# A change to a kernel

A Trainium2 kernel in raw Bass. Each change is traced through the code before it is run; then its result is given, and at the end why.

## The inputs

From the reference program:

~~~python
kernel_name = 'mk_adaln_d1_jaxref_r4_58890e'
_drawn_inputs = setup_inputs
def setup_inputs(seed: int=0):
    np.random.seed(seed)
    _w = jnp.asarray
    def _L0_attn_setup():
        import jax, jax.numpy as jnp
        import numpy as np
        B, T, EMB, HEADS = (4, 512, 256, 16)
        CHUNK = EMB // HEADS
        key = jax.random.key(seed)
        kx, kq, kk, kv, ku = jax.random.split(key, 5)
        s = CHUNK ** (-0.5)
        return {'x': jax.random.normal(kx, (B, T, EMB), jnp.float32), 'Wq': jax.random.normal(kq, (CHUNK, CHUNK), jnp.float32) * s, 'Wk': jax.random.normal(kk, (CHUNK, CHUNK), jnp.float32) * s, 'Wv': jax.random.normal(kv, (CHUNK, CHUNK), jnp.float32) * s, 'Wu': jax.random.normal(ku, (EMB, EMB), jnp.float32) * EMB ** (-0.5), 'bu': jnp.zeros((EMB,), jnp.float32)}
    _L0_attn_in = _L0_attn_setup()
    def _L0_ffn_setup():
        import jax, jax.numpy as jnp
        import numpy as np
        E = 16
        K = 4
        NG = 4
        TG = 2
        SCALE = 2.5
        NORM_TOPK = True
        H = 256
        I = 128
        SH_I = I * 2
        B, S = (2, 512)
        key = jax.random.key(seed)
        ks = jax.random.split(key, 9)
        def w(k, shape, fan_in):
            return jax.random.normal(k, shape, jnp.float32) * (1.0 / np.sqrt(fan_in))
        return {'hidden_states': jax.random.normal(ks[0], (B, S, H), jnp.float32), 'gate_w': w(ks[1], (E, H), H), 'gate_bias': jnp.zeros((E,), jnp.float32), 'Wg': w(ks[2], (E, I, H), H), 'Wu': w(ks[3], (E, I, H), H), 'Wd': w(ks[4], (E, H, I), I), 'Ws_g': w(ks[5], (SH_I, H), H), 'Ws_u': w(ks[6], (SH_I, H), H), 'Ws_d': w(ks[7], (H, SH_I), SH_I)}
    _L0_ffn_in = _L0_ffn_setup()
    _L0_c = _w((lambda *s: np.random.randn(*s).astype(np.float32) * 0.05)(1, 256))
    _L0_wmod = _w((lambda *s: np.random.randn(*s).astype(np.float32) * 0.05)(256, 6 * 256) * 256 ** (-0.5))
    _d = {'L0_attn_x': _L0_attn_in['x'], 'L0_attn_Wq': _L0_attn_in['Wq'], 'L0_attn_Wk': _L0_attn_in['Wk'], 'L0_attn_Wv': _L0_attn_in['Wv'], 'L0_attn_Wu': _L0_attn_in['Wu'], 'L0_attn_bu': _L0_attn_in['bu'], 'L0_ffn_gate_w': _L0_ffn_in['gate_w'], 'L0_ffn_gate_bias': _L0_ffn_in['gate_bias'], 'L0_ffn_Wg': _L0_ffn_in['Wg'], 'L0_ffn_Wu': _L0_ffn_in['Wu'], 'L0_ffn_Wd': _L0_ffn_in['Wd'], 'L0_ffn_Ws_g': _L0_ffn_in['Ws_g'], 'L0_ffn_Ws_u': _L0_ffn_in['Ws_u'], 'L0_ffn_Ws_d': _L0_ffn_in['Ws_d'], 'L0_c': _L0_c, 'L0_wmod': _L0_wmod}
    _x0 = _d['L0_attn_x']
    _d['L0_attn_x'] = jax.random.normal(jax.random.fold_in(jax.random.key(seed), 1), (1, 4096, 256), dtype=_x0.dtype)
    del _x0
    return _d
def setup_inputs(seed=0):
    import zlib
    import numpy as np
    out = dict(_drawn_inputs(seed))
    spreads = {'L0_attn_bu': (0.0, 0.1), 'L0_ffn_gate_bias': (0.0, 0.1)}
    factors = {}
    for name, (base, spread) in spreads.items():
        noise = np.random.default_rng([zlib.crc32(name.encode()), seed]).standard_normal(out[name].shape)
        drawn = base * np.exp(spread * noise) if base else spread * noise
        out[name] = jnp.asarray(drawn.astype(out[name].dtype))
    for name, factor in factors.items():
        out[name] = (out[name] * factor).astype(out[name].dtype)
    return out
~~~

## The kernel

This version passes the check below. Parts that the changes do not touch are left out, as marked.

~~~python
from contextlib import ExitStack
import concourse.bass as bass
from concourse import mybir
F32 = mybir.dt.float32
F32R = mybir.dt.float32r
BF16 = mybir.dt.bfloat16
ALU = mybir.AluOpType
ACT = mybir.ActivationFunctionType
AX_X = mybir.AxisListType.X
P = 128
T = 4096
D = 256
H = 16
C = D // H
NS = D // P
NT = T // P
BW = 512
NB = T // BW
TPB = BW // P
# ... lines 20 to 27 left out
E = 16
# ... lines 29 to 32 left out
I = 128
U = E + 2
WU = 2 * NS * I + D
# ... lines 36 to 40 left out
def prepare(nc, t, d):
    with ExitStack() as ctx:
        def sb(name, shape, dt):
            return ctx.enter_context(nc.sbuf_tensor(name, shape, dt))
        def sem(name):
            return ctx.enter_context(nc.semaphore(name))
        QKR = 4
        wmod = sb("wmod", [P, NS, 6 * D], F32)
# ... lines 49 to 53 left out
        hT = t["h2"]
        xn = sb("xn", [P, 2, TPB, D], F32)
        stats = sb("stats", [P, NT, 6], F32)
        mv = sb("mv", [P, NT, 2], F32)
        ve = sb("ve", [P, NT], F32)
        rstd = sb("rstd", [P, NT], F32)
        half = sb("half", [P, NT], F32)
        grow = sb("grow", [1, 2 * D], F32)
        gtmp = sb("gtmp", [1, 3, D], F32)
        burow = sb("burow", [1, D], F32)
# ... lines 64 to 67 left out
        tp = [ctx.enter_context(nc.psum_tensor(f"tp{i}", [P, BW], F32)) for i in range(2)]
        qk = [ctx.enter_context(nc.psum_tensor(f"qk{i}", [P, BW], F32)) for i in range(QKR)]
        modp = ctx.enter_context(nc.psum_tensor("modp", [P, BW], F32))
# ... lines 71 to 76 left out
        s_grow, s_bc, s_ve, s_rstd, s_xn = sem("ga_row"), sem("ga_bcast"), sem("ve"), sem("rstd"), sem("xn")
        s_tp, s_hT, s_wbd = sem("transposed"), sem("hT_ready"), sem("wbd_ready")
        s_qk, s_p1, s_r, s_p2, s_p3 = sem("qk_psum"), sem("part1"), sem("rest"), sem("part2"), sem("part3")
        GT = NT // 4
        chunks = [(b, s, w) for b in range(NB) for s in range(NS) for w in range(2)]
        with nc.Block() as block:
            @block.sync
            def _(sp):
# ... lines 85 to 91 left out
                for which in ("qs", "ks"):
                    for k in range(3):
                        sp.dma_start(d[which][k, D:HPAD * C, :], t["qst"][0][0:C, :]).then_inc(s_zero, 16)
# ... lines 95 to 102 left out
            def _(pool):
# ... lines 104 to 110 left out
                link(pool.memset(t["identf"][:, :], 0.0))
                link(pool.affine_select(out=t["identf"][:, :], in_=t["identf"][:, :], compare_op=ALU.not_equal,
# ... lines 113 to 125 left out
                link(pool.memset(t["v"][:, :, D:HPAD * C], 0.0))
# ... lines 127 to 147 left out
            def _(dve):
# ... lines 149 to 154 left out
                link(dve.tensor_copy(t["identb"][:, :], t["identf"][:, :]))
                link(dve.tensor_tensor(t["sel"][:, :], t["identf"][:, 0:32], t["identf"][:, 32:64], ALU.add))
                link(dve.tensor_tensor(t["sel"][:, :], t["sel"][:, :], t["identf"][:, 64:96], ALU.add))
                link(dve.tensor_tensor(t["sel"][:, :], t["sel"][:, :], t["identf"][:, 96:128], ALU.add))
                dve.wait_ge(s_wr, 16 * 3 * P // C)
                scale = float(D) ** -0.25
# ... lines 161 to 172 left out
                def gates():
                    floor_gate(t["mod"][:, 10:12], gbt)
                    link(dve.tensor_copy(t["gb"][:, :], gbt[:, 0, :]))
                    link(dve.tensor_copy(gtmp[:, 0, :], modp[0:1, 16:16 + D]))
                    floor_gate(gtmp[:, 0, :], gtmp)
                    link(dve.tensor_copy(grow[:, 0:D], gtmp[:, 0, :]))
                    dve.wait_ge(s_bu, 16)
                    dve.tensor_tensor(grow[:, D:2 * D], gtmp[:, 0, :], burow[:, :], ALU.mult).then_inc(s_mod, 1)
# ... lines 181 to 187 left out
                def statistics(g):
# ... lines 189 to 193 left out
                    for i in ts:
                        ins = dve.bn_aggr(mv[:, i, :], stats[:, i, :])
                    link(ins)
                    dve.tensor_scalar(ve[:, ts[0]:ts[-1] + 1], mv[:, ts[0]:ts[-1] + 1, 1], EPS, None,
                                      ALU.add).then_inc(s_ve, 1)
                def normalised(b):
                    dve.wait_ge(s_rstd, b // 2 + 1)
                    if b >= 2:
                        dve.wait_ge(s_tp, NS * (b - 1))
                    for i in range(TPB * b, TPB * (b + 1)):
                        dve.tensor_scalar(xn[:, b % 2, i % TPB, :], t["x"][:, i, :], mv[:, i, 0:1], rstd[:, i:i + 1],
                                          ALU.subtract, ALU.mult).then_inc(s_xn, 1)
# ... lines 206 to 214 left out
                normalised(0)
                statistics(1)
                normalised(1)
                gates()
                for b in range(NB):
                    if b % 2 == 0 and b // 2 + 2 < 4:
                        statistics(b // 2 + 2)
                    if b + 2 < NB:
                        normalised(b + 2)
# ... lines 224 to 227 left out
            def _(act):
# ... lines 229 to 235 left out
                def modulated(b):
                    for s in range(NS):
                        act.wait_ge(s_tp, NS * b + s + 1)
                        act.activation(hT[:, b, s, :], tp[s][:, :], ACT.Identity,
                                       scale=t["mod"][:, 2 + s:3 + s], bias=t["mod"][:, s:s + 1]).then_inc(s_hT, 1)
                def part2(c):
                    i = c % QKR
                    act.wait_ge(s_r, c + 1)
                    act.activation(parts[:, i, 1, :], rest[:, i, :], ACT.Copy).then_inc(s_p2, 1)
                modulated(0)
                for c, (b, s, w) in enumerate(chunks):
                    i = c % QKR
                    if c % 4 == 0 and b + 1 < NB:
                        modulated(b + 1)
# ... lines 250 to 252 left out
                    act.activation(parts[:, i, 0, :], qk[i][:, :], ACT.Copy).then_inc(s_p1, 1)
# ... lines 254 to 257 left out
            def _(pe):
# ... lines 259 to 264 left out
                for s in range(NS):
                    ins = pe.matmul(modp[0:1, 16:16 + D], scol[:, s:s + 1], wmod[:, s, 2 * D:3 * D],
# ... lines 267 to 270 left out
                def turn(b):
                    pe.wait_ge(s_xn, TPB * (b + 1))
                    for s in range(NS):
                        if b:
                            pe.wait_ge(s_hT, NS * (b - 1) + s + 1)
                        for i in range(TPB):
                            ins = pe.transpose(tp[s][:, i * P:(i + 1) * P],
                                               xn[:, b % 2, i, s * P:(s + 1) * P], t["identf"][:, :])
                        ins.then_inc(s_tp, 1)
                turn(0)
                for c, (b, s, w) in enumerate(chunks):
                    if c % 4 == 0:
                        if b + 1 < NB:
                            turn(b + 1)
# ... lines 285 to 292 left out
UNITS = [(slot, j, k) for slot in (0, 1) for j in range(NB) for k in range(TPB * (j + 1))]
# ... lines 294 to 302 left out
def schedule():
    ahead = [job for j in range(LEAD) for job in tile_jobs(0, j)]
    pair = [job for slot, j in [(0, j) for j in range(LEAD, NB)] + [(1, j) for j in range(NB)] +
# ... lines 306 to 319 left out
    for i, job in enumerate(ahead):
        maxima(job, -MT_LAG)
        if i % 3 == 2 and i // 3 < NT // 2:
            events.append(("VP", i // 3))
    assert len(ahead) // 3 >= NT // 2
# ... lines 325 to 328 left out
    for s in range(NU + WRAP):
# ... lines 330 to 341 left out
        if k == TPB * NB - 1:
# ... lines 343 to 366 left out
    def wait(self, name, mark=None):
# ... lines 368 to 380 left out
def attend(nc, t, d):
    with ExitStack() as ctx:
        def sb(name, shape, dt):
            return ctx.enter_context(nc.sbuf_tensor(name, shape, dt))
        NP = 8
        prob = sb("prob", [P, NP, BW], F32)
        mx = sb("mx", [P, M_SLOTS, TPB, NB // SW], F32)
# ... lines 388 to 393 left out
        S = [ctx.enter_context(nc.psum_tensor(f"S{i}", [P, SW * BW], F32)) for i in range(S_SLOTS)]
        ST = [ctx.enter_context(nc.psum_tensor(f"ST{i}", [P, BW], F32)) for i in range(ST_SLOTS)]
        O = ctx.enter_context(nc.psum_tensor("O", [P, BW], F32))
        M = ctx.enter_context(nc.psum_tensor("M", [P, BW], F32))
# ... lines 398 to 400 left out
        q = {n: ctx.enter_context(nc.semaphore("at_" + n)) for n in names}
        s_vp, s_vc = ctx.enter_context(nc.semaphore("vp_full")), ctx.enter_context(nc.semaphore("v_copied"))
        qst, kst, vpad = t["qst"], t["kst"], t["vpad"]
        prologue, turn = schedule()
        def run(eng, section, over=()):
# ... lines 406 to 413 left out
            with eng.Fori(0, H // 2) as pair:
                part(turn, pair * 2)
# ... lines 416 to 424 left out
        with nc.Block() as block:
# ... lines 426 to 437 left out
            def _(pe):
                read = []
                mrow = {}
                def section(events, led, _):
# ... lines 442 to 444 left out
                    for kind, e in events:
# ... lines 446 to 464 left out
                        elif kind == "VP":
                            if e >= ST_SLOTS:
                                pe.wait_ge(s_vc, e - ST_SLOTS + 1)
                            for i in range(2):
                                n = 2 * e + i
                                for s in range(NS):
                                    ins = pe.matmul(ST[e % ST_SLOTS][:, i * D + s * P:i * D + (s + 1) * P],
                                                    t["h2"][:, n // TPB, s, n % TPB * P:(n % TPB + 1) * P],
# ... lines 473 to 485 left out
                        elif kind == "ST":
# ... lines 487 to 489 left out
                            if s == 0:
                                pe.wait_ge(s_vc, NT // 2)
# ... lines 492 to 535 left out
            def _(act):
                def vcopy(slot, head):
                    act.activation(vpad[slot][:, :, 0:C], t["v"][:, :, bass.ds(head * C, C)],
                                   ACT.Copy).then_inc(q["v_full"], 1)
                def section(events, led, h):
                    for kind, e in events:
                        if kind == "VP":
                            act.wait_ge(s_vp, e + 1)
                            act.activation(t["v"][:, 2 * e:2 * e + 2, 0:D],
                                           ST[e % ST_SLOTS][:, :].rearrange("p (a n) -> p a n", a=2),
                                           ACT.Copy).then_inc(s_vc, 1)
                        elif kind == "MT":
# ... lines 548 to 550 left out
                            act.activation(qst[slot][ROWS:SROWS, j * BW:(j + 1) * BW], M[ROWS:SROWS, :],
                                           ACT.Copy).then_inc(q["m_copied"], 1)
# ... lines 553 to 563 left out
                        elif kind == "OD":
# ... lines 565 to 567 left out
                            act.activation(od[0:rows, j % 2, :], O[0:rows, :], ACT.Copy).then_inc(q["od_done"], 1)
                        elif kind == "V":
                            if events is prologue:
                                act.wait_ge(s_vc, NT // 2)
# ... lines 572 to 574 left out
                        elif kind == "FREE":
                            act.activation(tok[:, 0:1], t["mod"][0:1, 0:1], ACT.Copy).then_inc(q["heads_free"], 1)
# ... lines 577 to 593 left out
                            dve.tensor_reduce(mq[:, j % M_SLOTS, :], mx[:, j % M_SLOTS, :, 0:c + 1], AX_X,
                                              ALU.max).then_inc(q["m_full"], 1)
                        elif kind == "YO":
                            slot, j = e
                            led.raised("y_full")
                            led.wait("y_full")
                            y = M[:, 0:32 * TPB].rearrange("p (a c) -> p a c", c=32)
                            dve.reciprocal(rl[:, j % 2, :], y[:, :, C]).then_inc(q["y_chain"], 1)
                            led.raised("y_chain")
                            led.wait("y_chain")
                            dve.tensor_tensor(
                                t["y"][:, TPB * j:TPB * j + TPB, bass.ds((h + slot) * C, C)], y[:, :, 0:C],
                                rl[:, j % 2, :].unsqueeze(2).broadcast_to([P, TPB, C]),
                                ALU.mult).then_inc(q["y_done"], 1)
                run(dve, section)
            @block.gpsimd
            def _(pool):
                def section(events, led, h):
                    for kind, e in events:
                        if kind == "X":
                            x = t["x"][:, bass.ds(h * 2 + e, 1), :].rearrange("p a n -> p (a n)")
                            pool.tensor_tensor(x, x, t["gab"][:, D:2 * D], ALU.add)
                        elif kind == "S" and e[2]:
                            j = e[1][1] % M_SLOTS
                            led.raised("m_full")
                            led.wait("m_full")
                            pool.tensor_scalar(nm[:, j, :], mq[:, j, :], -1.0, None,
                                               ALU.mult).then_inc(q["s_last_read"], 1)
                            pool.tensor_scalar(mt[:, j, :, 0], mq[:, j, :], -1.0, None,
                                               ALU.mult).then_inc(q["pool_chain"], 1)
                            led.raised("pool_chain")
                            led.wait("pool_chain")
                            pool.tensor_tensor(mt[:, j, :, 1], nm[:, j, :], mt[:, j, :, 0],
                                               ALU.subtract).then_inc(q["mt_full"], 1)
                run(pool, section)
def project(nc, t, d):
    with ExitStack() as ctx:
        def sb(name, shape, dt):
            return ctx.enter_context(nc.sbuf_tensor(name, shape, dt))
        def sem(name):
            return ctx.enter_context(nc.semaphore(name))
        WR = 3
        QT = 2 * TPB
        cuts = [[u for u in range(U) if u * NB // U == b] for b in range(NB)]
        wraw = sb("wraw", [P, WR, WU], F32)
        wu = sb("wu", [P, NS, D], F32)
# ... lines 640 to 646 stand in the diff
        rstd = sb("rstd2", [P, 2, TPB], F32)
        half = sb("half2", [P, TPB], F32)
        sc = sb("sc", [P, NT, E], F32)
        sfc = sb("sfc", [P, QT, E], F32)
        left = sb("left", [P, QT, E], F32)
        gs = sb("gs", [P, QT, NG], F32)
        grank = sb("grank", [P, QT, NG], F32)
        gtmp = sb("gtmp2", [P, QT, NG], F32)
        top = sb("top", [P, QT, 8], F32)
        wsum = sb("wsum", [P, QT], F32)
        cwe = sb("cwe", [P, 4, P], F32)
        cwT = sb("cwT", [P, 4, P], F32)
# ... lines 659 to 666 stand in the diff
        s_tpy, s_yT, s_wus, s_pj, s_x1r = sem("tpy"), sem("yT_ready"), sem("wu_scaled"), sem("pj"), sem("x1_ready")
# ... lines 668 to 673 stand in the diff
                for u in range(U):
                    if u >= WR:
                        sp.wait_ge(s_cut, u - WR + 1)
                    sp.dma_start(wraw[:, u % WR, :], d["wcat"][u]).then_inc(s_w[u % WR], 16)
            @block.scalar
            def _(act):
                act.dma_start(wu[:, :, :], d["WuT"].rearrange("(s p) n -> p s n", p=P)).then_inc(s_wu, 16)
                act.dma_start(gwT[:, :, :], d["gwT"].rearrange("(s p) n -> p s n", p=P)).then_inc(s_gw, 16)
                act.dma_start(bias[:, :], d["gbias"].unsqueeze(0).broadcast_to([P, E])).then_inc(s_bias, 16)
                def turned(b):
                    if b >= 1:
                        act.wait_ge(s_pj, 2 * b)
                    for s in range(NS):
                        act.wait_ge(s_tpy, NS * b + s + 1)
                        act.activation(yT[:, s, :], tpy[s][:, :], ACT.Copy).then_inc(s_yT, 1)
# ... lines 689 to 709 stand in the diff
                                       scale=t["mod"][:, 8 + s:9 + s],
                                       bias=t["mod"][:, 6 + s:7 + s]).then_inc(s_h2, 1)
# ... lines 712 to 723 stand in the diff
            def _(pool):
                pool.memset(half[:, :], -0.5).then_inc(s_half, 1)
                pool.wait_ge(s_half, 1)
                for b in range(NB):
                    pool.wait_ge(s_ve, b + 1)
                    pool.tensor_tensor(rstd[:, b % 2, :], ve[:, b % 2, :], half[:, :], ALU.pow).then_inc(s_rstd, 1)
                    for u in cuts[b]:
                        pool.wait_ge(s_hi, u + 1)
                        pool.tensor_tensor(wlo[:, u, :], wraw[:, u % WR, :], whi[:, u, :],
                                           ALU.subtract).then_inc(s_cut, 1)
            @block.vector
            def _(dve):
                n = [0]
                def link(ins):
                    n[0] += 1
                    ins.then_inc(s_dve, 1)
                    dve.wait_ge(s_dve, n[0])
                dve.wait_ge(s_wu, 16)
                for s in range(NS):
                    dve.tensor_tensor(wu[:, s, :], wu[:, s, :], t["gab"][:, 0:D], ALU.mult).then_inc(s_wus, 1)
                def residual(b):
                    for i in range(2):
                        dve.wait_ge(s_pj, 2 * b + i + 1)
                        x = t["x"][:, TPB * b + 2 * i:TPB * b + 2 * i + 2, :]
                        dve.tensor_tensor(x, x, pj[i][:, :].rearrange("p (a n) -> p a n", a=2),
                                          ALU.add).then_inc(s_x1r, 1)
                    dve.wait_ge(s_x1r, 2 * b + 2)
                    for i in range(TPB):
                        ins = dve.bn_stats(stats[:, b % 2, i, :], t["x"][:, TPB * b + i, :])
                    link(ins)
                    for i in range(TPB):
                        ins = dve.bn_aggr(mv[:, b % 2, i, :], stats[:, b % 2, i, :])
                    link(ins)
# ... lines 757 to 765 stand in the diff
                    dve.wait_ge(s_sig, g + 1)
                    dve.wait_ge(s_bias, 16)
                    link(dve.tensor_tensor(sfc[:, :, :], score, bias[:, :].unsqueeze(1).broadcast_to([P, QT, E]),
                                           ALU.add))
                    g4 = sfc[:, :, :].rearrange("p t (g k) -> p t g k", k=E // NG)
                    pairs = [(a, b) for a in range(4) for b in range(a + 1, 4)]
                    for m, (a, b) in enumerate(pairs):
                        dst = gtmp if m else gs
                        link(dve.tensor_tensor(dst[:, :, :], g4[:, :, :, a], g4[:, :, :, b], ALU.add))
                        if m:
                            link(dve.tensor_tensor(gs[:, :, :], gs[:, :, :], gtmp[:, :, :], ALU.max))
                    for i in range(NG):
                        ins = dve.memset(grank[:, :, i:i + 1], float(NG - 1 - i))
                    link(ins)
                    for k in range(1, NG):
                        n = NG - k
                        link(dve.tensor_tensor(gtmp[:, :, 0:n], gs[:, :, 0:n], gs[:, :, k:NG], ALU.is_ge))
                        link(dve.tensor_tensor(grank[:, :, k:NG], grank[:, :, k:NG], gtmp[:, :, 0:n], ALU.add))
                        link(dve.tensor_tensor(grank[:, :, 0:n], grank[:, :, 0:n], gtmp[:, :, 0:n], ALU.subtract))
                    link(dve.tensor_scalar(gtmp[:, :, :], grank[:, :, :], float(TG) - 0.5, None, ALU.is_lt))
                    keep = gtmp[:, :, :].unsqueeze(3).broadcast_to([P, QT, NG, E // NG])
                    link(dve.tensor_tensor(g4, g4, keep, ALU.mult))
                    link(dve.tensor_scalar(gtmp[:, :, :], gtmp[:, :, :], -1.0, -MASKED, ALU.add, ALU.mult))
                    link(dve.tensor_tensor(g4, g4, keep, ALU.add))
                    for i in range(QT):
                        ins = dve.max(top[:, i, :], sfc[:, i, :])
                    link(ins)
                    link(dve.memset(top[:, :, TOPK:8], MASKED))
                    for i in range(QT):
                        ins = dve.match_replace(left[:, i, :], top[:, i, :], sfc[:, i, :], MASKED)
                    link(ins)
                    link(dve.tensor_tensor(left[:, :, :], sfc[:, :, :], left[:, :, :], ALU.is_gt))
                    link(dve.tensor_tensor(score, score, left[:, :, :], ALU.mult))
                    link(dve.tensor_reduce(wsum[:, :], score, AX_X, ALU.add))
                    link(dve.tensor_scalar(wsum[:, :], wsum[:, :], 1e-20, None, ALU.add))
                    link(dve.reciprocal(wsum[:, :], wsum[:, :]))
# ... lines 802 to 815 stand in the diff
                    for s in range(NS):
                        if b >= 1:
                            pe.wait_ge(s_yT, NS * (b - 1) + s + 1)
                        for i in range(TPB):
                            ins = pe.transpose(tpy[s][:, i * P:(i + 1) * P],
                                               t["y"][:, TPB * b + i, s * P:(s + 1) * P], t["identf"][:, :])
                        ins.then_inc(s_tpy, 1)
                def proj(b):
                    pe.wait_ge(s_yT, NS * (b + 1))
                    for i in range(TPB):
                        if b >= 1 and i % 2 == 0:
                            pe.wait_ge(s_x1r, 2 * (b - 1) + i // 2 + 1)
                        for s in range(NS):
                            ins = pe.matmul(pj[i // 2][:, (i % 2) * D:(i % 2 + 1) * D],
                                            yT[:, s, i * P:(i + 1) * P], wu[:, s, :],
                                            start=(s == 0), stop=(s == NS - 1))
                        if i % 2:
                            ins.then_inc(s_pj, 1)
                def normed(b):
                    pe.wait_ge(s_xn, TPB * (b + 1))
                    for s in range(NS):
# ... lines 837 to 873 stand in the diff
            return ctx.enter_context(nc.sbuf_tensor(name, shape, dt))
        whi, wlo, h2 = t["whi"], t["wlo"], t["h2"]
        HC = E // 4
        hhi = sb("hhi", [P, 2, NS, BW], F32R)
        hlo = sb("hlo", [P, 2, NS, BW], F32R)
        cwb = sb("cwb", [P, 2 * HC, BW], F32)
        sg = sb("sg", [P, 2, BW], F32)
        pr = sb("pr", [P, 2, BW], F32)
        ahi = sb("ahi", [P, 2, BW], F32R)
        alo = sb("alo", [P, 2, BW], F32R)
        x1 = sb("x1b", [P, 2, TPB * D], F32)
        tok = sb("tok4", [1, 2], F32)
        hg = [ctx.enter_context(nc.psum_tensor(f"hg{i}", [P, BW], F32)) for i in range(2)]
        hu = [ctx.enter_context(nc.psum_tensor(f"hu{i}", [P, BW], F32)) for i in range(2)]
        ya = [ctx.enter_context(nc.psum_tensor(f"ya{i}", [P, NS, BW], F32)) for i in range(2)]
        names = ("h_full", "h_free", "gu_full", "silu", "dve_chain", "pr_full", "ahi_done", "act_full", "y_full",
                 "z_add", "z_full", "zt_full", "out_full", "cw_free", "x1_in0", "x1_in1", "cw_in0", "cw_in1",
                 "out_done0", "out_done1")
        q = {n: ctx.enter_context(nc.semaphore("ex_" + n)) for n in names}
        z = sb("z", [P, NS, BW], F32)
        def settle(eng, counts):
            for n, c in counts:
                eng.wait_ge(q[n], c)
            eng.drain()
            for n, c in counts:
                eng.nop().then_inc(q[n], -c)
        seq = [(p, u) for p in range(2) for u in range(U)]
        NQ = len(seq)
        with nc.Block() as block:
            @block.sync
            def _(sp):
                sp.sem_inc(q["cw_free"], 2)
                with sp.Fori(0, NB // 2) as pair:
                    b = pair * 2
                    for p in range(2):
                        sp.dma_start(x1[:, p, :], d["x1"][bass.ds(b + p, 1), :, :].rearrange("a p n -> (a p) n")
                                     ).then_inc(q[f"x1_in{p}"], 16)
                        for k in range(4):
                            sp.wait_ge(q["cw_free"], 4 * p + k + 1)
                            src = d["cw"][bass.ds(pair, 1), k * HC:(k + 1) * HC, p * BW:(p + 1) * BW]
                            sp.dma_start(cwb[:, k % 2 * HC:(k % 2 + 1) * HC, :], src.broadcast_to([P, HC, BW])
                                         ).then_inc(q[f"cw_in{k % 2}"], 16)
                    for p in range(2):
                        sp.wait_ge(q["out_full"], p + 1)
                        dst = d["out"][bass.ds((b + p) * TPB, TPB), :, :].rearrange("a p n -> p a n")
                        sp.dma_start(dst, x1[:, p, :].rearrange("p (a n) -> p a n", a=TPB)
# ... lines 920 to 926 left out
            def _(pool):
                pool.sem_inc(q["h_free"], 2)
                with pool.Fori(0, NB // 2) as pair:
                    b = pair * 2
                    for p in range(2):
                        pool.wait_ge(q["h_free"], p + 1)
                        src = h2[:, bass.ds(b + p, 1), :, :].rearrange("p a s n -> p (a s) n")
# ... lines 934 to 939 left out
            def _(pe):
                def up(n):
# ... lines 942 to 944 left out
                    for k, bank in ((0, hg[n % 2]), (1, hu[n % 2])):
                        m = 0
                        for s in range(NS):
                            c0 = (k * NS + s) * I
                            for w, h in ((whi, hhi), (whi, hlo), (wlo, hhi)):
# ... lines 950 to 953 left out
                def down(n):
                    p, u = seq[n]
                    pe.wait_ge(q["act_full"], n + 1)
                    for s in range(NS):
                        c0 = 2 * NS * I + s * P
                        for m, (w, a) in enumerate(((whi, ahi), (whi, alo), (wlo, ahi))):
# ... lines 960 to 963 left out
                def back(p):
                    pe.wait_ge(q["z_full"], 2 * p + 2)
                    out = ya[p][:, :, :].rearrange("p s (i n) -> p (s i) n", n=D)
                    for i in range(TPB):
                        for s in range(NS):
                            ins = pe.transpose(out[:, i, s * P:(s + 1) * P], z[:, s, i * P:(i + 1) * P],
                                               t["identf"][:, :])
                    ins.then_inc(q["zt_full"], 1)
                with pe.Fori(0, NB // 2):
# ... lines 973 to 982 left out
            def _(act):
                def scaled(p):
                    for s in range(NS):
                        act.wait_ge(q["z_add"], 2 * p + s + 1)
                        act.activation(z[:, s, :], z[:, s, :], ACT.Copy, scale=t["gb"][:, s:s + 1]
                                       ).then_inc(q["z_full"], 1)
                def token(name):
                    act.activation(tok[:, 0:1], t["mod"][0:1, 0:1], ACT.Copy).then_inc(q[name], 1)
                def high(n):
                    act.wait_ge(q["pr_full"], n + 1)
                    act.activation(ahi[:, n % 2, :], pr[:, n % 2, :], ACT.Copy).then_inc(q["ahi_done"], 1)
                    if seq[n][1] < E and seq[n][1] % HC == HC - 1:
                        token("cw_free")
                with act.Fori(0, NB // 2):
                    for n in range(NQ):
# ... lines 998 to 1001 left out
                        high(n)
# ... lines 1003 to 1007 left out
            def _(dve):
                with dve.Fori(0, NB // 2) as pair:
                    b = pair * 2
                    chain = [0]
                    def summed(p):
                        dve.wait_ge(q["y_full"], p + 1)
                        for s in range(NS):
                            dve.tensor_tensor(z[:, s, :], ya[p][:, s, :],
                                              h2[:, bass.ds(b + p, 1), s, :].rearrange("p a n -> p (a n)"), ALU.add).then_inc(q["z_add"], 1)
# ... lines 1017 to 1021 left out
                    for n in range(NQ):
                        p, u = seq[n]
                        dve.wait_ge(q["silu"], n + 1)
                        if u < E:
# ... lines 1026 to 1047 left out
def build(nc, d):
    with ExitStack() as ctx:
        def sb(c, name, shape, dt):
            return c.enter_context(nc.sbuf_tensor(name, shape, dt))
        t = {}
        t["identf"] = sb(ctx, "identf", [P, P], F32)
        t["mod"] = sb(ctx, "mod", [P, 12], F32)
        t["gb"] = sb(ctx, "gb", [P, NS], F32)
        t["h2"] = sb(ctx, "h2", [P, NB, NS, BW], F32)
        t["y"] = t["h2"][:, :, :, :].rearrange("p b s n -> p (b s n)").rearrange("p (i n) -> p i n", n=D)
        with ExitStack() as mid:
            t["gab"] = sb(mid, "gab", [P, 2 * D], F32)
            t["x"] = sb(mid, "xres", [P, NT, D], F32)
            with ExitStack() as early:
# ... lines 1062 to 1066 left out
                t["v"] = sb(early, "v", [P, NT, HPAD * C], F32)
                t["vpad"] = [sb(early, f"vpad{i}", [P, NT, 32], F32) for i in range(2)]
# ... lines 1069 to 1072 left out
            for name in ("whi", "wlo"):
                t[name] = ctx.enter_context(nc.sbuf_tensor(name, [P, U, WU], F32R, side="right"))
            project(nc, t, d)
        experts(nc, t, d)
_OUT = ((1, T, D), "float32")
def kernel(**inputs):
# ... lines 1079 to 1082 left out
    def units(w, s):
        both = _np.concatenate([w, s.reshape(2, I, D)], axis=0)
        return both.transpose(0, 2, 1).reshape(U, NS, P, I).transpose(0, 2, 1, 3).reshape(U, P, NS * I)
    down = _np.concatenate([a["L0_ffn_Wd"].transpose(0, 2, 1), a["L0_ffn_Ws_d"].T.reshape(2, I, D)], axis=0)
    arrays = {
        "x": a["L0_attn_x"], "c": a["L0_c"], "wmod": a["L0_wmod"], "bu": a["L0_attn_bu"],
        "WqT": a["L0_attn_Wq"].T, "WkT": a["L0_attn_Wk"].T, "WvT": a["L0_attn_Wv"].T,
        "WuT": a["L0_attn_Wu"].T, "gwT": a["L0_ffn_gate_w"].T, "gbias": a["L0_ffn_gate_bias"],
# ... lines 1091 to 1099 left out
    d["x1"] = nc.dram_tensor("x1", [NB, P, TPB * D], F32).ap()
    d["cw"] = nc.dram_tensor("cw", [NB // 2, E, 2 * BW], F32).ap()
# ... lines 1102 to 1106 left out
~~~

## The check

Each version is built for the chip and then run in the instruction-level simulator with its race detector on. The run must end, and the outputs must be finite and agree with the reference within bounds. A version can fail by a data race, a semaphore race, a deadlock, NaN or inf, wrong values, a read of memory that it has not written, or a refusal by the build. The simulator fills memory that was never written with NaN and refuses most reads of bytes that still belong to an earlier tile.

## Change 1, to the kernel above

~~~diff
--- before.py
+++ after.py
@@ -640,7 +640,7 @@
         gwT = sb("gwT", [P, NS, E], F32)
         bias = sb("bias", [P, E], F32)
         yT = sb("yT", [P, NS, BW], F32)
-        xn = sb("xn2", [P, TPB, D], F32)
+        xn = sb("xn2", [P, 2, TPB, D], F32)
         stats = sb("stats2", [P, 2, TPB, 6], F32)
         mv = sb("mv2", [P, 2, TPB, 2], F32)
         ve = sb("ve2", [P, 2, TPB], F32)
@@ -659,8 +659,7 @@
         tpy = [ctx.enter_context(nc.psum_tensor(f"tpy{i}", [P, BW], F32)) for i in range(2)]
         pj = [ctx.enter_context(nc.psum_tensor(f"pj{i}", [P, BW], F32)) for i in range(2)]
         tpx = [ctx.enter_context(nc.psum_tensor(f"tpx{i}", [P, BW], F32)) for i in range(2)]
-        gl = ctx.enter_context(nc.psum_tensor("gl", [P, NT * E], F32))
-        tpc = ctx.enter_context(nc.psum_tensor("tpc", [P, 4 * P], F32))
+        gl = [ctx.enter_context(nc.psum_tensor(f"gl{i}", [P, 2, P], F32)) for i in range(2)]
         s_w = [sem(f"wraw_in{i}") for i in range(WR)]
         s_wu, s_gw, s_bias, s_x1, s_cwo = sem("wu_in"), sem("gw_in"), sem("bias_in"), sem("x1_out"), sem("cw_out")
         s_hi, s_dve, s_cut, s_half = sem("high_parts"), sem("dve_chain2"), sem("cut"), sem("half_ready")
@@ -668,6 +667,7 @@
         s_ve, s_rstd, s_xn, s_tpx, s_h2 = sem("ve_ready"), sem("rstd_ready"), sem("xn_ready"), sem("tpx"), sem("h2_ready")
         s_gl, s_sig, s_cw, s_tpc, s_cwT = sem("gl"), sem("sigmoid"), sem("cw_ready"), sem("tpc"), sem("cwT_ready")
         whi, wlo = t["whi"], t["wlo"]
+        STEPS = NB + 5
         with nc.Block() as block:
             @block.sync
             def _(sp):
@@ -689,21 +689,18 @@
                 def sigmoid(g):
                     act.wait_ge(s_gl, g + 1)
                     act.activation(sc[:, g * QT:(g + 1) * QT, :],
-                                   gl[:, g * P:(g + 1) * P].rearrange("p (a n) -> p a n", n=E),
+                                   gl[g % 2][:, 0, :].rearrange("p (a n) -> p a n", n=E),
                                    ACT.Sigmoid).then_inc(s_sig, 1)
                 def weights(g):
                     act.wait_ge(s_tpc, g + 1)
-                    act.activation(cwT[:, g, :], tpc[:, g * P:(g + 1) * P], ACT.Copy).then_inc(s_cwT, 1)
+                    act.activation(cwT[:, g, :], gl[g % 2][:, 1, :], ACT.Copy).then_inc(s_cwT, 1)
                     act.wait_ge(s_cwT, g + 1)
                     dst = d["cw"][g].rearrange("e (a k) -> (e a) k", k=P)
                     act.dma_start(dst, cwT[:, g, :]).then_inc(s_cwo, 16)
-                turned(0)
-                for b in range(NB):
-                    if b + 1 < NB:
-                        turned(b + 1)
-                    for u in cuts[b]:
-                        act.wait_ge(s_w[u % WR], 16 * (u // WR + 1))
-                        act.activation(whi[:, u, :], wraw[:, u % WR, :], ACT.Copy).then_inc(s_hi, 1)
+                def high(u):
+                    act.wait_ge(s_w[u % WR], 16 * (u // WR + 1))
+                    act.activation(whi[:, u, :], wraw[:, u % WR, :], ACT.Copy).then_inc(s_hi, 1)
+                def modulated(b):
                     for s in range(NS):
                         act.wait_ge(s_tpx, NS * b + s + 1)
                         act.activation(t["h2"][:, b, s, :], tpx[s][:, :], ACT.Identity,
@@ -712,12 +709,18 @@
                     act.wait_ge(s_x1r, 2 * (b + 1))
                     act.dma_start(d["x1"][b], t["x"][:, TPB * b:TPB * b + TPB, :].rearrange(
                         "p a n -> p (a n)")).then_inc(s_x1, 16)
-                    if b >= 2 and b % 2 == 0:
-                        sigmoid(b // 2 - 1)
-                    if b >= 3 and b % 2:
-                        weights((b - 3) // 2)
-                sigmoid(3)
-                weights(3)
+                for k in range(STEPS):
+                    if k < NB:
+                        turned(k)
+                    if 0 < k <= NB:
+                        for u in cuts[k - 1]:
+                            high(u)
+                    if 0 <= k - 3 < NB:
+                        modulated(k - 3)
+                    if k >= 5 and k % 2:
+                        sigmoid((k - 5) // 2)
+                    if k >= 6 and k % 2 == 0:
+                        weights((k - 6) // 2)
                 act.wait_ge(s_x1, 16 * NB)
                 act.wait_ge(s_cwo, 64)
             @block.gpsimd
@@ -757,9 +760,10 @@
                     dve.tensor_scalar(ve[:, b % 2, :], mv[:, b % 2, :, 1], EPS, None, ALU.add).then_inc(s_ve, 1)
                 def normalised(b):
                     dve.wait_ge(s_rstd, b + 1)
-                    dve.wait_ge(s_tpx, NS * b)
+                    if b >= 2:
+                        dve.wait_ge(s_tpx, NS * (b - 1))
                     for i in range(TPB):
-                        dve.tensor_scalar(xn[:, i, :], t["x"][:, TPB * b + i, :], mv[:, b % 2, i, 0:1],
+                        dve.tensor_scalar(xn[:, b % 2, i, :], t["x"][:, TPB * b + i, :], mv[:, b % 2, i, 0:1],
                                           rstd[:, b % 2, i:i + 1], ALU.subtract, ALU.mult).then_inc(s_xn, 1)
                 def router(g):
                     score = sc[:, g * QT:(g + 1) * QT, :]
@@ -802,14 +806,13 @@
                     link(dve.tensor_scalar(wsum[:, :], wsum[:, :], RSCALE, None, ALU.mult))
                     dve.tensor_tensor(cwe[:, g, :].rearrange("p (e a) -> p a e", e=E), score,
                                       wsum[:, :].unsqueeze(2).broadcast_to([P, QT, E]), ALU.mult).then_inc(s_cw, 1)
-                residual(0)
-                for b in range(NB):
-                    if b + 1 < NB:
-                        residual(b + 1)
-                    normalised(b)
-                    if b >= 2 and b % 2 == 0:
-                        router(b // 2 - 1)
-                router(3)
+                for k in range(STEPS):
+                    if 0 <= k - 1 < NB:
+                        residual(k - 1)
+                    if 0 <= k - 2 < NB:
+                        normalised(k - 2)
+                    if k >= 5 and k % 2:
+                        router((k - 5) // 2)
             @block.tensor
             def _(pe):
                 def turn(b):
@@ -837,37 +840,38 @@
                         if b >= 1:
                             pe.wait_ge(s_h2, NS * (b - 1) + s + 1)
                         for i in range(TPB):
-                            ins = pe.transpose(tpx[s][:, i * P:(i + 1) * P], xn[:, i, s * P:(s + 1) * P],
+                            ins = pe.transpose(tpx[s][:, i * P:(i + 1) * P], xn[:, b % 2, i, s * P:(s + 1) * P],
                                                t["identf"][:, :])
                         ins.then_inc(s_tpx, 1)
                 def logits(b):
                     pe.wait_ge(s_h2, NS * (b + 1))
-                    for i in range(TPB * b, TPB * b + TPB):
+                    if b >= 4:
+                        pe.wait_ge(s_cwT, b // 2 - 1)
+                    for i in range(TPB):
+                        n = b % 2 * TPB + i
                         for s in range(NS):
-                            ins = pe.matmul(gl[:, i * E:(i + 1) * E], t["h2"][:, b, s, (i - TPB * b) * P:(i - TPB * b + 1) * P], gwT[:, s, :],
+                            ins = pe.matmul(gl[b // 2 % 2][:, 0, n * E:(n + 1) * E],
+                                            t["h2"][:, b, s, i * P:(i + 1) * P], gwT[:, s, :],
                                             start=(s == 0), stop=(s == NS - 1))
                     if b % 2:
                         ins.then_inc(s_gl, 1)
                 def weights(g):
                     pe.wait_ge(s_cw, g + 1)
-                    pe.transpose(tpc[:, g * P:(g + 1) * P], cwe[:, g, :], t["identf"][:, :]).then_inc(s_tpc, 1)
-                turn(0)
-                pe.wait_ge(s_wus, NS)
-                turn(1)
-                proj(0)
-                pe.wait_ge(s_gw, 16)
-                for b in range(NB):
-                    if b + 2 < NB:
-                        turn(b + 2)
-                    if b + 1 < NB:
-                        proj(b + 1)
-                    normed(b)
-                    if b >= 1:
-                        logits(b - 1)
-                    if b >= 3 and b % 2:
-                        weights((b - 3) // 2)
-                logits(NB - 1)
-                weights(3)
+                    pe.transpose(gl[g % 2][:, 1, :], cwe[:, g, :], t["identf"][:, :]).then_inc(s_tpc, 1)
+                for k in range(STEPS):
+                    if k < NB:
+                        turn(k)
+                    if k == 1:
+                        pe.wait_ge(s_wus, NS)
+                        pe.wait_ge(s_gw, 16)
+                    if 0 <= k - 1 < NB:
+                        proj(k - 1)
+                    if 0 <= k - 3 < NB:
+                        normed(k - 3)
+                    if 0 <= k - 4 < NB:
+                        logits(k - 4)
+                    if k >= 6 and k % 2 == 0:
+                        weights((k - 6) // 2)
 def experts(nc, t, d):
     with ExitStack() as ctx:
         def sb(name, shape, dt):
~~~

### Trace

1. The hunks in order.
- `xn2` becomes `[P, 2, TPB, D]`: 8192 bytes per partition instead of 4096.
- PSUM `gl` (2048 bytes) and `tpc` (2048 bytes) become `gl[0]`, `gl[1]`, each `[P, 2, P]` F32, 1024 bytes. Half 0 holds logits, half 1 the transposed weights.
- `STEPS = NB + 5` = 13.
- ACT: `sigmoid(g)` and `weights(g)` read `gl[g % 2]`. The loop becomes `turned(k)`, `high` of `cuts[k-1]`, `modulated(k-3)`, sigmoid at k = 5, 7, 9, 11, weights at 6, 8, 10, 12.
- DVE: `normalised(b)` writes `xn[:, b % 2]` and waits `s_tpx >= NS * (b - 1)` from b = 2. The loop becomes `residual(k-1)`, `normalised(k-2)`, router at k = 5, 7, 9, 11.
- PE: `normed` reads `xn[:, b % 2]`, `logits` gains a wait on `s_cwT` from b = 4, and the loop becomes turn(k), proj(k-1), normed(k-3), logits(k-4), weights at 6, 8, 10, 12.

2. Does SBUF still hold? Growth is 4 KiB, so the sum is due. Persistent: identf 512, mod 48, gb 8, h2 32768, gab 2048, xres 32768, whi and wlo 2 × 18·768·4 = 110592; together 178744. Project: wraw 9216, wu 2048, gwT 128, bias 64, yT 4096, xn 8192, stats 192, mv 64, ve 32, rstd 32, half 16, sc 2048, sfc and left 1024, gs/grank/gtmp 384, top 256, wsum 32, cwe and cwT 4096; together 31920. Total 210664, against about 212,800. It fits with about 2,100 bytes spare, enough for small rounding of the short rows.

3. PSUM has tpy 2, pj 2, tpx 2 full banks, then two 1 KiB tensors. Space fits with or without padding. Whether `gl[0]` and `gl[1]` lie in different banks is returned to in step 8.

4. xn slots. `normalised(0)` and `(1)` write slots 0 and 1 unguarded, with no earlier reader. `normalised(2)` waits `s_tpx >= 2`, both halves of normed(0), the last reader of slot 0. `normalised(7)` waits 12, normed(0..5). PE `normed(b)` waits `s_xn >= 4(b+1)`, so the write precedes the read. The two-slot guard is exact.

5. Statistics. DVE order is res0, res1, norm0, res2, norm1, and so on, the same relative order as before, with router moved after norm3, norm5, norm7 and at the end. `ve[b % 2]` is rewritten by residual(b) after normalised(b-2), which waited `s_rstd >= b-1`, so Pool's pow(b-2) has read it. Pool's pow(b) waits `s_ve >= b+1`, raised after residual(b), whose `link` waits come after normalised(b-2) on the in-order DVE queue. The `rstd` and `mv` slots hold.

6. Liveness, k = 0: PE turn(0), ACT turned(0). At k = 1: turn(1) waits `s_yT` of turned(0); proj(0) follows `s_wus` and `s_gw`; ACT turned(1) waits `s_pj >= 2`, from proj(0) after turn(1). The same shape holds for all k ≤ 7: proj(k-1) wants residual(k-2), DVE step k-1. ACT high for cuts[b] needs loads released by `s_cut` of unit u-3. The cuts are 0,1,2 | 3,4 | 5,6 | 7,8 | 9,10,11 | ..., so u-3 always lies in an earlier cut, and Pool reaches it after residual(b-1), DVE step k-1. Middle trip k = 5: normed(2) needs `s_xn >= 12` from DVE step 4 and `s_h2 >= 4` from ACT step 4; logits(1) raises `s_gl` to 1; sigmoid(0) then router(0) follow. At k = 6, PE weights(0) needs `s_cw >= 1`, then ACT weights(0). At k = 8, logits(4) needs `s_cwT >= 4//2-1 = 1`, raised at ACT step 6. Last trips: logits(7) at 11, sigmoid(3) and router(3) at 11, weights(3) at 12 on both engines. No cycle appears, and g runs 0..3 everywhere, so `s_cwo` reaches 64.

7. Reuse of `gl`. Within one buffer: logits(0), (1) write; sigmoid(0) reads after `s_gl >= 1`; the transpose waits `s_cw >= 1`, which follows router(0) and hence `s_sig >= 1`; ACT copies after `s_tpc >= 1`; logits(4) waits `s_cwT >= 1`. Logits(5) waits 1, logits(6) and (7) wait 2. No PE write overlaps an ACT read in that buffer. Across buffers, can logits(2) into `gl[1]` run while sigmoid(0) reads `gl[0]`? Logits(2) needs `s_h2 >= 6`, raised by modulated(2), just before sigmoid(0) on ACT; normed(3) needs norm3, before router(0). Nothing orders the pair, unlike the former loop, where norm3 came after router(0).

8. So correctness needs the two buffers in separate banks. The Trainium skill's PSUM page says two engines in one bank and quadrant at once collide even at different columns. The byte ranges are disjoint. The printed lines do not give the raw allocator's placement of a 1 KiB tensor: if packed, both lie in the seventh bank and collide; if each starts its own bank, eight banks are used and the pair is legal. This stays the one unresolved risk, resting on the builder.

9. Accumulation bits. Each logits column pair is a start matmul followed at once by its stop matmul, so no other start intervenes in an open group. The start clears bits over the bank, but bits only; the half 1 data survives and had already been copied before the next use. The transpose is a complete write.

10. Aliasing: `t["y"]` is h2 memory. Block b of y and `h2[:, b]` are the same 1024 elements per partition. Modulated(b) waits for normed(b)'s transposes, PE step b+3; turn(b) ran at step b, and matmuls complete in program order, so y is already read. The tpx and tpy banks keep their per-s waits on `s_h2` and `s_yT`; pj keeps its `s_x1r` wait.

11. Removed waits. The prologue `turn(0)`, `s_wus`, `turn(1)`, `proj(0)`, `s_gw` reappears at k = 0 and 1; logits first runs at k = 4, after `s_gw`. `x1` DMAs still wait `s_x1r >= 2(b+1)`. Shapes: sigmoid takes 128 columns as 8 by 16; the transpose writes 128 columns. Both are legal and cover what is read.

12. Weighing: no certain fault was found. The riskiest access is logits(2) in `gl[1]` beside sigmoid(0) in `gl[0]`. Disjoint buffers close the byte race, and separate banks would close the collision. Same-buffer reuse is closed by `pe.wait_ge(s_cwT, b // 2 - 1)`. The forecast is a pass, with a bank conflict as the chief alternative.

Verdict before the run: it passes the check (chance of passing: 76 in 100).

### Result

The version passed the check.

## Why change 1 passed

A near version failed with a data race:

~~~text
PsumBankConflict: PSUM bank conflict (core 0): PE WRITE(gl) and the earlier Activation READ(gl) both use PSUM bank 6, partitions 0-31, and nothing orders them: the earlier instruction is Activation instruction #2770 and engine PE is only synchronized with Activation instructions through #2768.
Prior Instruction I-5179 : ACT Activation wait:S[gl]>=1 out=[dt.float32@sc_set:[[512, 128], [1, 128]]] in=[dt.float32@gl_set:[[512, 128], [1, 128]], 0, 1, 0] func=ActivationFunctionType.Sigmoid  update:S[sigmoid]++1
[cut]
~~~

From that version to this one (the hunks that bear on the fault; one other is left out):

~~~diff
--- before.py
+++ after.py
@@ -660,6 +660,5 @@
         pj = [ctx.enter_context(nc.psum_tensor(f"pj{i}", [P, BW], F32)) for i in range(2)]
         tpx = [ctx.enter_context(nc.psum_tensor(f"tpx{i}", [P, BW], F32)) for i in range(2)]
-        gl = ctx.enter_context(nc.psum_tensor("gl", [P, NT * E], F32))
-        tpc = ctx.enter_context(nc.psum_tensor("tpc", [P, 4 * P], F32))
+        gl = [ctx.enter_context(nc.psum_tensor(f"gl{i}", [P, 2, P], F32)) for i in range(2)]
         s_w = [sem(f"wraw_in{i}") for i in range(WR)]
         s_wu, s_gw, s_bias, s_x1, s_cwo = sem("wu_in"), sem("gw_in"), sem("bias_in"), sem("x1_out"), sem("cw_out")
@@ -691,9 +690,9 @@
                     act.wait_ge(s_gl, g + 1)
                     act.activation(sc[:, g * QT:(g + 1) * QT, :],
-                                   gl[:, g * P:(g + 1) * P].rearrange("p (a n) -> p a n", n=E),
+                                   gl[g % 2][:, 0, :].rearrange("p (a n) -> p a n", n=E),
                                    ACT.Sigmoid).then_inc(s_sig, 1)
                 def weights(g):
                     act.wait_ge(s_tpc, g + 1)
-                    act.activation(cwT[:, g, :], tpc[:, g * P:(g + 1) * P], ACT.Copy).then_inc(s_cwT, 1)
+                    act.activation(cwT[:, g, :], gl[g % 2][:, 1, :], ACT.Copy).then_inc(s_cwT, 1)
                     act.wait_ge(s_cwT, g + 1)
                     dst = d["cw"][g].rearrange("e (a k) -> (e a) k", k=P)
@@ -847,7 +846,11 @@
                 def logits(b):
                     pe.wait_ge(s_h2, NS * (b + 1))
-                    for i in range(TPB * b, TPB * b + TPB):
+                    if b >= 4:
+                        pe.wait_ge(s_cwT, b // 2 - 1)
+                    for i in range(TPB):
+                        n = b % 2 * TPB + i
                         for s in range(NS):
-                            ins = pe.matmul(gl[:, i * E:(i + 1) * E], t["h2"][:, b, s, (i - TPB * b) * P:(i - TPB * b + 1) * P], gwT[:, s, :],
+                            ins = pe.matmul(gl[b // 2 % 2][:, 0, n * E:(n + 1) * E],
+                                            t["h2"][:, b, s, i * P:(i + 1) * P], gwT[:, s, :],
                                             start=(s == 0), stop=(s == NS - 1))
                     if b % 2:
~~~

The tightest place is group 0's sigmoid against group 1's first logits. On ACT at k = 5, `modulated(2)` raises `s_h2` to 6 and `sigmoid(0)` comes later. On PE at k = 6, `logits(2)` waits only for `s_h2 >= 6`, and `normed(3)` needs `normalised(3)`, which DVE issues before `router(0)`. So nothing orders that write after the sigmoid's read.

In the near version both used the one `gl`: `sigmoid(0)` read columns 0 to 127 and `logits(2)` wrote from column 128. The message names PE WRITE(gl) against Activation READ(gl) in bank 6, with a Sigmoid waiting on `S[gl]>=1`. The PE instruction is not named; `logits(2)` is the likely one. The deciding rule, from the message and the PSUM skill page, is that two engines must be ordered per bank and quadrant, even at disjoint columns.

This version keeps the missing order but moves the pair apart: `gl[b // 2 % 2]` sends `logits(2)` to `gl1` while sigmoid reads `gl0`. The clean run implies separate banks. Return to a buffer is held by `pe.wait_ge(s_cwT, b // 2 - 1)`, so `logits(4)` waits for 1.

In the starting kernel `normalised(3)` followed `router(0)`, which waited on `s_sig`, so `normed(3)` delayed `logits(2)`.

On a chip. No chip run of this version is shown, and a pass in the simulator leaves that open.

The trace in hindsight. The forecast was right. Step 7 decided it: it found that `logits(2)` and `sigmoid(0)` are unordered and saw why the starting loop had ordered them. The recount agrees: 178744 + 31920 = 210664 bytes, about 2,100 below about 212,800; `s_tpx` waits of 2 and 12; `s_cwT` waits of 1, 1, 2, 2 for `logits(4)` to `logits(7)`. Step 8 left the placement of the two 1 KiB PSUM tensors open, a guess about the builder. The clean run settles it for the simulator: packed into one bank, this unordered pair should have been reported as the near version's was.

To carry over. When a pipeline reorder moves a producer earlier, look for PSUM pairs that were ordered only through the old sequence, and check them by bank and quadrant, since disjoint columns do not separate two engines. Where two engines are not ordered, alternating PSUM buffers serve only if they lie in different banks or quadrants and the return to each buffer is ordered after its last reader.
